# A change to a kernel

A Trainium2 kernel in raw Bass. Each change is traced through the code before it is run; then its result is given, and at the end why.

## The inputs

The reference program's inputs, by name, type and shape:

~~~text
L0_attn_x: float32 [2, 2048, 256]
L0_attn_norm_w: float32 [256]
L0_attn_in_proj_w: float32 [1024, 256]
L0_attn_conv_w: float32 [512, 4]
L0_attn_conv_b: float32 [512]
L0_attn_x_proj_w: float32 [48, 512]
L0_attn_dt_proj_w: float32 [512, 16]
L0_attn_dt_proj_b: float32 [512]
L0_attn_A_log: float32 [512, 16]
L0_attn_D: float32 [512]
L0_attn_out_proj_w: float32 [256, 512]
L0_ffn_w1_w: float32 [1024, 256]
L0_ffn_w1_s: float32 [1024]
L0_ffn_w2_w: float32 [1024, 256]
L0_ffn_w2_s: float32 [1024]
L0_ffn_h1_w: float32 [1024, 1024]
L0_ffn_h1_s: float32 [1024]
L0_ffn_h2_w: float32 [1024, 1024]
L0_ffn_h2_s: float32 [1024]
L0_ffn_w3_w: float32 [256, 1024]
L0_ffn_w3_s: float32 [256]
~~~

## The kernel

This version passes the check below. Parts that the changes do not touch are left out, as marked.

~~~python
from contextlib import ExitStack
import concourse.bass as bass
from concourse import mybir
ALU = mybir.AluOpType
ACT = mybir.ActivationFunctionType
AX = mybir.AxisListType
F32 = mybir.dt.float32
F32R = mybir.dt.float32r
I32 = mybir.dt.int32
P = 128
T = 256
TT = T // P
# ... lines 13 to 15 left out
class Steps:
    def __init__(self, sem, names):
        self.sem, self.names = sem, list(names)
        self.per_chunk = len(self.names)
    def at(self, chunk, name):
        return chunk * self.per_chunk + (2 * self.per_chunk + self.names.index(name) + 1)
    def piece(self, chunk, index):
        return chunk * (16 * self.per_chunk) + index * 16 + (2 * self.per_chunk + 1) * 16
def build(nc, x, in_proj, x_proj, dt_proj, out_proj, w1, w2, h1, h2, w3, cols, w3_s, out):
    B, L, DM = x.shape
    R, DI = dt_proj.shape
    N = (x_proj.shape[1] - R) // 2
    HID = w1.shape[1]
    CONV = 4
    DT, KM, HM = DI // P, DM // P, HID // P
# ... lines 31 to 33 left out
    at, col_at = 0, {}
# ... lines 35 to 42 left out
    with ctx:
        def sb(name, shape, dt=F32):
            return ctx.enter_context(nc.sbuf_tensor(name, shape, dt))
        def pb(name, shape):
            return ctx.enter_context(nc.psum_tensor(name, shape, F32))
# ... lines 48 to 56 stand in the diff
        w_h1 = sb("w_h1", [P, HM, HID], F32R)
        w_h2 = sb("w_h2", [P, HM, HID], F32R)
        w_3 = sb("w_3", [P, HM, DM], F32R)
        s_3 = sb("s_3", [P, DM])
        col = sb("col", [P, COLS])
# ... lines 62 to 85 stand in the diff
        xt = sb("xt", [P, TT, DM])
        o = sb("o", [P, TT, DM])
        x1_both = sb("x1", [P, 2, TT, DM])
# ... lines 89 to 103 left out
        STAGES = [(w, src, k) for w, src, n in ((w_1, w1, KM), (w_2, w2, KM), (w_h1, h1, HM), (w_h2, h2, HM))
                  for k in range(n)] + [(w_3, w3, k) for k in range(0, HM, SC // DM)]
        inexact = sb("inexact", [1, 1])
        some_inexact = sb("some_inexact", [1, 1], I32)
# ... lines 108 to 115 stand in the diff
            return col[:, col_at[name] + i:col_at[name] + i + n]
# ... lines 117 to 127 stand in the diff
                        ["hi1_1", "lo1_1", "hi2_1", "lo2_1", "out", "stats", "aggr", "w", "n1", "n2", "r",
# ... lines 129 to 146 stand in the diff
        tail_pool = Steps(sem("tail_pool"), ["lo0_0"])
# ... lines 148 to 153 stand in the diff
        end_piece_in = Steps(sem("end_piece_in"), range(END_PIECES))
        end_piece_used = Steps(sem("end_piece_used"), range(END_PIECES))
        cols_in = sem("cols_in")
        small_in = sem("small_in")
        late_in = sem("late_in")
        stage_in = [sem(f"stage_in{i}") for i in range(3)]
        stage_hi = sem("stage_hi")
        stage_marked = sem("stage_marked")
# ... lines 162 to 168 stand in the diff
        staging = [Rw[:, i * HM // 2:(i + 1) * HM // 2, :].rearrange("p a b -> p (a b)") for i in range(2)]
        staging.append(x1_both[:, :, :, :].rearrange("p i t d -> p (i t d)"))
        counts = fP[0][0:1, :, :].rearrange("p a b -> p (a b)")
        def start(eng, *steps):
            for s in steps:
                eng.sem_inc(s.sem, 2 * s.per_chunk)
# ... lines 175 to 187 left out
        HALVES = 2 * N
# ... lines 189 to 193 left out
        def slot(par, n):
            return (n + par) % 3
# ... lines 196 to 210 stand in the diff
                    return tail_vec, c - 1, "xf_lo"
                if name == "w3":
                    return end_vec, c - 2, "out"
                if name.startswith("h2"):
                    return end_act, c - 2, name
                if name.startswith("h1"):
                    return tail_act, c - 1, name
                return (tail_act if name[0] == "a" else tail_vec), c - 1, f"{name[0]}{2 * int(name[1:]) + 1}"
            assert len(USES) % 2 == 1
            at = USES.index(use) - 2
            while at >= 0:
                of_end = USES[at] == "w3" or USES[at].startswith("h2")
                if end if of_end else tail:
                    return reader(c, USES[at])
                at -= 2
            return reader(c - 1, USES[at + len(USES)])
        block = ctx.enter_context(nc.Block())
        @block.sync
        def _(sp):
            start(sp, xh_in, xt_in, out_stored, tail_piece_in, end_piece_in)
            sp.sem_inc(tail_piece_in.sem, 30 * TAIL_PIECES)
            sp.sem_inc(end_piece_in.sem, 30 * END_PIECES)
            sp.dma_start(xh[:, :, :], x_in[0]).then_inc(xh_in.sem, 16)
# ... lines 234 to 242 stand in the diff
            def load_stage(s):
                w, src, k = STAGES[s]
# ... lines 245 to 304 left out
            sp.wait_ge(out_stored.sem, out_stored.at(CHUNKS - 1, "landed"))
# ... lines 306 to 324 stand in the diff
                    pool.wait_ge(head_vec.sem, head_vec.at(h, "res"))
                    pool.wait_ge(head_act.sem, head_act.at(h, "l"))
                    pool.tensor_tensor(X[hp][:, :, :], X[hp][:, :, :], e_sp[:, :, :],
                                       ALU.add).then_inc(head_pool.sem, 1)
                if hs == 29:
                    pool.wait_ge(head_vec.sem, head_vec.at(h, "delta"))
# ... lines 331 to 339 left out
            def end_step(g, gp, hs):
                if hs == 0:
                    low_half(tail_act, g, "hi1_0").then_inc(end_pool.sem, 1)
                if hs == 12:
                    low_half(end_act, g, "hi2_0").then_inc(end_pool.sem, 1)
            def body(c, par, scan=False, head=False, tail=False, end=False, prepare=False,
# ... lines 346 to 368 stand in the diff
                    mm = pe.matmul(dst, lhs(i), rhs(i), start=(i == 0), stop=(i == k - 1))
                return mm
            def split_products(dst, w, cols_, hi, lo, k, used, landed, chunk, piece):
                for i in range(k):
                    if piece is None:
                        pe.matmul(dst, w[:, i, cols_], hi[:, i, :], start=(i == 0), stop=False)
                        mm = pe.matmul(dst, w[:, i, cols_], lo[:, i, :], start=False, stop=(i == k - 1))
                    else:
# ... lines 377 to 380 left out
                        mm = pe.matmul(dst, part, lo[:, i, :].bitcast(F32), start=False, stop=(i == k - 1))
                        if i % 2 == 1:
                            mm.then_inc(used.sem, 1)
                if piece is not None:
# ... lines 385 to 413 stand in the diff
                                              ident[:, :])
                    mm.then_inc(head_pe.sem, 1)
                if 10 <= hs < 14:
                    q = hs - 10
                    if q == 0:
                        pe.wait_ge(head_act.sem, head_act.at(h, "hT"))
                        pe.wait_ge(head_act.sem, head_act.at(h - 1, "v1"))
                    else:
                        pe.wait_ge(head_act.sem, head_act.at(h, ("hT", "u0", "u1")[q - 1]))
                    for d in range(2):
                        m = 2 * q + d
                        mm = products(hP[(q + 1) % 2][:, d, :], lambda k: w_in[:, k, m * P:(m + 1) * P],
                                      lambda k: hT[:, k, :], KM)
                    mm.then_inc(head_pe.sem, 1)
                if hs == 20:
                    pe.wait_ge(head_act.sem, head_act.at(h, "z0"))
                    products(hP[1][0:XC, 0, :], lambda k: w_x[:, k, :], lambda k: uc[hp][:, k, :],
                             DT).then_inc(head_pe.sem, 1)
# ... lines 432 to 443 stand in the diff
                    pe.wait_ge(tail_vec.sem, tail_vec.at(f, "xf_lo"))
                steps, chunk, reader = last_reader(f + 1, name)
                pe.wait_ge(steps.sem, steps.at(chunk, reader))
                for t in range(2):
                    m = 2 * i + t
                    mm = split_products(ring(1 - fp, name)[:, t, :], (w_1, w_2)[which], slice(m * P, (m + 1) * P),
# ... lines 450 to 469 left out
            def last_product(g, gp, stream, tail):
# ... lines 471 to 486 left out
                if stream:
                    pe.wait_ge(end_piece_used.sem, end_piece_used.at(g, END_PIECES - 1))
                    mm = pe.nop()
# ... lines 490 to 495 stand in the diff
                    for t in range(TT):
# ... lines 497 to 503 stand in the diff
                    for k in range(KM):
                        for t in range(TT):
                            mm = pe.transpose(ring(1 - fp, "xfT")[:, k, t * P:(t + 1) * P],
# ... lines 507 to 520 left out
            def end_step(g, gp, hs, tail):
# ... lines 522 to 526 left out
                if hs == 14:
                    with pe.If(some_lo[0] != 0):
                        last_product(g, gp, True, tail)
                    with pe.Else():
                        last_product(g, gp, False, tail)
            def body(c, par, scan=False, head=False, tail=False, end=False, prepare=False,
# ... lines 533 to 547 stand in the diff
                        tail_step(c - 1, 1 - par, hs)
                    if head:
# ... lines 550 to 552 left out
                    for s in stages_at(c, hs - 1):
                        pe.wait_ge(stage_marked, s + 1)
                        for i in range(2):
                            mm = pe.matmul(counts, ones[:, :], staging[s % 3][:, i * 2 * T:(i + 1) * 2 * T],
# ... lines 557 to 560 left out
                        some_lo[0] = pe.value_load(some_inexact[0:1, 0:1], min_val=0, max_val=1)
# ... lines 562 to 568 stand in the diff
            act.wait_ge(A_made, 1)
            act.mul(A[:, :], A[:, :], -1.0).then_inc(A_made, 1)
            act.wait_ge(A_made, 2)
            def round_stage(s):
                w, src, k = STAGES[s]
# ... lines 574 to 602 stand in the diff
                                       scale=sm[:, r, t:t + 1], bias=sm[:, r + 1, t:t + 1])
                return a
            def head_step(h, hp, hs):
                if hs in (3, 5):
                    i, src, w = (1, 0, "w") if hs == 3 else (2, 6, "w2")
# ... lines 608 to 617 left out
                    act.wait_ge(head_pe.sem, head_pe.at(h, "hT"))
# ... lines 619 to 627 left out
                if hs == 13:
                    act.wait_ge(head_act.sem, head_act.at(h, "u1"))
                    act.wait_ge(tail_pe.sem, tail_pe.at(h - 2, "out"))
                    for d in range(DT):
                        a = act.activation(uc[hp][:, d, :], u_ext[:, d, CONV - 1:], ACT.Identity,
                                           scale=c_("conv_w", d * CONV + CONV - 1), bias=c_("conv_b", d))
# ... lines 634 to 644 stand in the diff
                        a = act.activation(delta[hp][:, d, :], hP[q][:, i, :], ACT.Relu, bias=c_("dt_b", d))
                    a.then_inc(head_act.sem, 1)
# ... lines 647 to 653 stand in the diff
                if head:
                    act.wait_ge(head_vec.sem, head_vec.at(h, "tap2"))
                    act.activation(uc[hp][:, :, :], uc[hp][:, :, :], ACT.Silu).then_inc(head_act.sem, 1)
                    act.wait_ge(head_pe.sem, head_pe.at(h, "z0"))
                    act.activation(z[hp][:, 0:2, :], hP[1][:, :, :], ACT.Silu).then_inc(head_act.sem, 1)
                if tail:
                    act.wait_ge(tail_act.sem, tail_act.at(f, f"a{HM - 1}"))
                    for i in range(2):
                        half = slice(i * HM // 2, (i + 1) * HM // 2)
                        act.activation(Rw[:, half, :], Rw[:, half, :], ACT.Silu).then_inc(tail_act.sem, 1)
                if head:
                    act.wait_ge(head_pe.sem, head_pe.at(h, "z1"))
# ... lines 666 to 685 stand in the diff
                    if hs == 15:
                        act.wait_ge(end_pool.sem, end_pool.at(f - 1, "lo2_0"))
                        act.wait_ge(end_vec.sem, end_vec.at(f - 1, "lo2_1"))
# ... lines 689 to 696 left out
                    act.wait_ge(end_pe.sem, end_pe.at(f - 1, "w3"))
# ... lines 698 to 717 left out
            def end_step(g, gp, hs):
# ... lines 719 to 733 left out
                if hs == 18:
                    act.wait_ge(end_vec.sem, end_vec.at(g, "nmr"))
                    normed(o, o, fsm, 3).then_inc(end_act.sem, 1)
            def body(c, par, scan=False, head=False, tail=False, end=False, prepare=False,
# ... lines 738 to 749 stand in the diff
                        tail_step(c - 1, 1 - par, hs)
                    if head:
                        head_step(c + 1, 1 - par, hs)
                    if hs == 19:
                        silus(c + 1, 1 - par, c - 1, 1 - par, head, tail)
                    for s in stages_at(c, hs):
                        round_stage(s)
# ... lines 757 to 768 stand in the diff
                n = SC // src.shape[1]
# ... lines 770 to 780 left out
            def stats(steps, c, names, src, stat, mv, w):
# ... lines 782 to 788 left out
                a.then_inc(steps.sem, 1)
                dve.wait_ge(steps.sem, steps.at(c, names[1]))
# ... lines 791 to 811 stand in the diff
                    stats(head_vec, h, ("x_stats", "x_aggr"), xh, hstat, hmv, hsm[:, 0, :])
                if hs == 4:
                    r1 = mr[hp][:, 0, :]
# ... lines 815 to 840 left out
                if hs in (14, 15, 16):
# ... lines 842 to 844 left out
                    else:
                        dve.wait_ge(head_vec.sem, head_vec.at(h, f"tap{k - 1}"))
                    for d in range(DT):
# ... lines 848 to 860 stand in the diff
                                      ALU.add, ALU.add).then_inc(head_vec.sem, 1)
                    dve.wait_ge(head_vec.sem, head_vec.at(h, "t1"))
                    dve.tensor_tensor(X[hp][:, :, :], e_sp[:, :, :], X[hp][:, :, :],
# ... lines 864 to 875 left out
            def split_input(f, fp):
                dve.wait_ge(tail_act.sem, tail_act.at(f, "xf_hi"))
                dve.wait_ge(end_pe.sem, end_pe.at(f - 1, "w3"))
# ... lines 879 to 894 stand in the diff
                        a = dve.scalar_tensor_tensor(o[:, t, :], xt[:, t, :], mr[fp][:, 0, t:t + 1],
                                                     ring(1 - fp, "out")[:, t, :], ALU.mult, ALU.add)
                    a.then_inc(tail_vec.sem, 1)
                    dve.wait_ge(tail_vec.sem, tail_vec.at(f, "o_mul"))
                    for t in range(TT):
                        a = dve.tensor_scalar(o[:, t, :], o[:, t, :], mr[fp][:, 1, t:t + 1], None, ALU.add)
# ... lines 901 to 917 stand in the diff
                if 16 <= hs < 20:
                    i = hs - 16
                    if 2 * i == HM // 2 and head:
                        dve.wait_ge(head_pe.sem, head_pe.at(f + 2, "z1"))
# ... lines 922 to 932 left out
                    dve.wait_ge(end_pe.sem, end_pe.at(f - 1, "w3"))
                    split_high(tail_vec, f, "gated1", tail_vec, "hi0_1")
            def end_step(g, gp, hs):
# ... lines 936 to 940 left out
                    dve.wait_ge(end_pe.sem, end_pe.at(g, "w3"))
                    dve.tensor_tensor(o[:, :, :], ring(gp, "w3")[:, :, :],
                                      s_3[:, None, :].broadcast_to([P, TT, DM]), ALU.mult).then_inc(end_vec.sem, 1)
# ... lines 944 to 949 left out
                if hs == 19:
                    dve.wait_ge(end_act.sem, end_act.at(g, "norm"))
                    dve.tensor_tensor(x1[gp][:, :, :], x1[gp][:, :, :], o[:, :, :], ALU.add).then_inc(end_vec.sem, 1)
            def body(c, par, scan=False, head=False, tail=False, end=False, prepare=False,
# ... lines 954 to 966 stand in the diff
                        end_step(c - 2, par, hs)
                    if tail:
# ... lines 969 to 982 left out
def kernel(**inputs):
# ... lines 984 to 989 left out
    A, F = "L0_attn_", "L0_ffn_"
# ... lines 991 to 1011 left out
~~~

## The check

Each version is built for the chip and then run in the instruction-level simulator with its race detector on. The run must end, and the outputs must be finite and agree with the reference within bounds. A version can fail by a data race, a semaphore race, a deadlock, NaN or inf, wrong values, a read of memory that it has not written, or a refusal by the build. The simulator fills memory that was never written with NaN and refuses most reads of bytes that still belong to an earlier tile. The race detector takes semaphore waits and drains, with what follows from them, as order. Queue order serves between TensorE's matmuls and transposes, except in the row-tile case below; on another engine it does not order a compute instruction's write after an earlier compute instruction's read, whatever the distance. It also counts as data races, when nothing orders them, two engines on one PSUM bank and 32-partition quadrant, reads included; two matmuls from different row tiles of one tiling mode into one bank and quadrant; and two Pool instructions in which different Q7 cores both read or both write the same 16 partitions, the cores being counted from each operand's start partition. A wait on an engine's compute instruction covers its earlier compute instructions. Most reads of SBUF or PSUM bytes last written under another tensor's name are refused, padding included.

## Change 1, to the kernel above

~~~diff
--- before.py
+++ after.py
@@ -48,9 +48,10 @@
         def sem(name):
             return ctx.enter_context(nc.semaphore(name))
         w_in = sb("w_in", [P, KM, 2 * DI])
-        XC = 4 * N + R
+        AT_DT, AT_C = 2 * 32, 3 * 32
+        XC = AT_C + N
         w_x = sb("w_x", [P, DT, XC])
-        w_dt = sb("w_dt", [XC, DI])[4 * N:XC, :]
+        w_dt = sb("w_dt", [AT_DT + R, DI])[AT_DT:AT_DT + R, :]
         w_out = sb("w_out", [P, DT, DM])
         w_1 = sb("w_1", [P, KM, HID], F32R)
         w_2 = sb("w_2", [P, KM, HID], F32R)
@@ -62,24 +63,25 @@
         A = sb("A", [P, DT * N])
         ident = sb("ident", [P, P])
         ones = sb("ones", [P, 1])
-        pick = sb("pick", [4 * N, 2 * N], F32R)
         xh = sb("xh", [P, TT, DM])
         u_ext = sb("u_ext", [P, DT, CONV - 1 + T])
         uc = [sb(f"uc{i}", [P, DT, T]) for i in range(2)]
         z = [sb(f"z{i}", [P, DT, T]) for i in range(2)]
         delta = [sb(f"delta{i}", [P, DT, T]) for i in range(2)]
         X = [sb(f"X{i}", [P, DT, T]) for i in range(2)]
-        BC = [sb(f"BC{i}", [4 * N, T], F32R) for i in range(2)]
+        xdbl = sb("xdbl", [XC, T])
+        CT = [sb(f"CT{i}", [P, TT, N]) for i in range(2)]
         e_sp = sb("e_sp", [P, DT, T])
         hn = e_sp[:, 0:2, :]
         hT = e_sp[:, 2:4, :]
-        dtx = e_sp[4 * N:XC, 3, :]
+        dtx = xdbl[AT_DT:AT_DT + R, :]
         hstat = sb("hstat", [P, TT, 6])
         hmv = sb("hmv", [P, TT, 2])
         hsm = sb("hsm", [P, 14, TT])
-        dA = [sb(f"dA{i}", [P, DT, T]) for i in range(2)]
-        Bs = sb("Bs", [P, T])
-        Cs = sb("Cs", [P, T])
+        LOADS, PER_LOAD = 8, N // 8
+        Bs = sb("Bs", [P, 2, PER_LOAD, T])
+        b_rows = nc.dram_tensor("b_rows", [2, N * T], F32, kind="Internal")
+        acc = sb("acc", [P, TT, DI])
         S = [sb(f"S{i}", [P, DT, T]) for i in range(3)]
         gate = sb("gate", [P, 1])
         carry = sb("carry", [P, N, DT])
@@ -108,8 +110,8 @@
         LAYER_PIECES = HM * HM // 2
         TAIL_PIECES = 2 * HM + LAYER_PIECES
         END_PIECES = LAYER_PIECES + TT * HM
-        yP = pb("yP", [P, DT, T])
-        bP = [pb(f"bP{i}", [P, 2, T]) for i in range(2)]
+        dA = [pb(f"dA{i}", [P, 2, T]) for i in range(2)]
+        sT = [pb(f"sT{i}", [P, DI]) for i in range(TT)]
         hP = [pb(f"hP{i}", [P, 2, T]) for i in range(2)]
         fP = [pb(f"fP{i}", [P, 2, T]) for i in range(2)]
         def c_(name, i, n=1):
@@ -117,11 +119,12 @@
         head_vec = Steps(sem("head_vec"),
                          ["x_stats", "x_aggr", "w", "n1", "n2", "r1", "q1", "q2", "w2", "nmr1",
                           "m1", "m2", "r2", "r12", "nmr12", "halo", "tap0", "tap1", "tap2",
-                          "bc_hi", "bc_lo", "t1", "res", "delta"])
+                          "t1", "res", "delta"])
         scan_vec = Steps(sem("scan_vec"),
-                         [f"{k}{n}" for n in range(N) for k in ("s0_", "s1_", "s2_", "s3_", "carry", "g")])
+                         [f"{k}{n}" for n in range(N) for k in ("d01_", "d23_")])
+        acc_vec = Steps(sem("acc_vec"), [f"y{t}_{n}" for n in range(N) for t in range(TT)])
         tail_vec = Steps(sem("tail_vec"),
-                         ["y_d", "yz", "o_mul", "o_add", "o_stats", "o_aggr", "o_w", "o_n1", "o_n2",
+                         ["y_d0", "y_d1", "yz", "o_mul", "o_add", "o_stats", "o_aggr", "o_w", "o_n1", "o_n2",
                           "o_r", "o_nmr", "x1", "x_stats", "x_aggr", "x_w", "x_n1", "x_n2", "x_r",
                           "x_nmr", "xf_lo"] + [f"b{m}" for m in range(HM)] + ["gated0", "gated1", "hi0_1", "lo0_1"])
         end_vec = Steps(sem("end_vec"),
@@ -129,18 +132,17 @@
                          "nmr", "sum"])
         head_act = Steps(sem("head_act"),
                          ["ln1", "ex1", "ln2", "ex2", "hn", "hT", "u0", "u1", "cbase", "silu", "z0", "z1",
-                          "dtx", "v0", "v1", "e", "l"])
-        scan_act = Steps(sem("scan_act"),
-                         [f"{k}{n}" for n in range(N) for k in ("b", "e0_", "e1_", "e2_", "e3_", "c")])
+                          "dtx", "v0", "v1", "e", "ct", "l"])
+        decay_act = Steps(sem("decay_act"), [f"{k}{n}" for n in range(N) for k in ("e01_", "e23_")])
+        carry_act = Steps(sem("carry_act"), [f"h{n}" for n in range(N)])
         tail_act = Steps(sem("tail_act"),
                          ["o_ln", "o_ex", "o_norm", "x_ln", "x_ex", "xf", "xf_hi"] + [f"a{m}" for m in range(HM)]
                          + ["silu0", "silu1", "hi0_0"] + [f"h1_{m}" for m in range(HM)] + ["gelu1_0", "hi1_0", "gelu1_1"])
         end_act = Steps(sem("end_act"), [f"h2_{m}" for m in range(HM)] + ["gelu2_0", "hi2_0", "gelu2_1", "ln", "ex", "norm"])
-        head_pe = Steps(sem("head_pe"), ["hT", "u0", "u1", "z0", "z1", "xp", "d0", "d1"])
-        bcast_pe = Steps(sem("bcast_pe"), [f"b{n}" for n in range(N)])
-        sum_pe = Steps(sem("sum_pe"), [f"y{n}" for n in range(N)])
+        head_pe = Steps(sem("head_pe"), ["hT", "u0", "u1", "z0", "z1", "xp", "d0", "d1", "cT"])
+        turn_pe = Steps(sem("turn_pe"), [f"t{t}_{n}" for n in range(N) for t in range(TT)])
         tail_pe = Steps(sem("tail_pe"),
-                        ["out", "xfT"] + [f"{branch}{i}" for i in range(HM // 2) for branch in "ab"] + [f"h1_{m}" for m in range(HM)])
+                        ["yT0", "yT1", "out", "xfT"] + [f"{branch}{i}" for i in range(HM // 2) for branch in "ab"] + [f"h1_{m}" for m in range(HM)])
         end_pe = Steps(sem("end_pe"), [f"h2_{m}" for m in range(HM)] + ["w3"])
         head_pool = Steps(sem("head_pool"), ["log1p", "X"])
         scan_pool = Steps(sem("scan_pool"), [f"dBu{n}" for n in range(N)])
@@ -148,6 +150,8 @@
         end_pool = Steps(sem("end_pool"), ["lo1_0", "lo2_0"])
         xh_in = Steps(sem("xh_in"), ["dma"] * 15 + ["landed"])
         xt_in = Steps(sem("xt_in"), ["dma"] * 15 + ["landed"])
+        b_stored = Steps(sem("b_stored"), ["dma"] * 15 + ["landed"])
+        b_in = Steps(sem("b_in"), range(LOADS))
         out_stored = Steps(sem("out_stored"), ["dma"] * 15 + ["landed"])
         tail_piece_in = Steps(sem("tail_piece_in"), range(TAIL_PIECES))
         tail_piece_used = Steps(sem("tail_piece_used"), range(TAIL_PIECES))
@@ -162,7 +166,7 @@
         stage_counted = sem("stage_counted")
         flag_set = sem("flag_set")
         ident_made = sem("ident_made")
-        pick_made = sem("pick_made")
+        gaps_clear = sem("gaps_clear")
         A_made = sem("A_made")
         carry_clear = sem("carry_clear")
         SMALL, LATE = 5, 2
@@ -196,15 +200,17 @@
         def slot_before(c, par, n):
             for m in range(n - 1, -1, -1):
                 if slot(par, m) == slot(par, n):
-                    return c, f"y{m}"
+                    return c, m
             for m in range(N - 1, -1, -1):
                 if slot(1 - par, m) == slot(par, n):
-                    return c - 1, f"y{m}"
-        USES = (["out"] + [f"h2_{m}" for m in range(HM)] + ["xfT", "w3"] + [f"{branch}{i}" for i in range(HM // 2) for branch in "ab"] + [f"h1_{m}" for m in range(HM)])
+                    return c - 1, m
+        USES = (["yT0", "yT1", "h2_0", "h2_1", "out"] + [f"h2_{m}" for m in range(2, HM)] + ["xfT", "w3"] + [f"{branch}{i}" for i in range(HM // 2) for branch in "ab"] + [f"h1_{m}" for m in range(HM)])
         def ring(par, use):
             return fP[(par + USES.index(use)) % 2]
         def last_reader(c, use, tail=True, end=True):
             def reader(c, name):
+                if name[:2] == "yT":
+                    return tail_vec, c - 1, f"y_d{name[2]}"
                 if name == "out":
                     return tail_vec, c - 1, "o_mul"
                 if name == "xfT":
@@ -234,9 +240,10 @@
             sp.dma_start(col[:, :], cols).then_inc(cols_in, 16)
             sp.dma_start(w_in[:, :, :], in_proj.rearrange("(k p) n -> p k n", p=P)).then_inc(small_in, 16)
             xp = x_proj.rearrange("(k p) n -> p k n", p=P)
-            sp.dma_start(w_x[:, :, 4 * N:XC], xp[:, :, 0:R]).then_inc(small_in, 16)
-            sp.dma_start(w_x[:, :, 0:2 * N], xp[:, :, R:R + 2 * N]).then_inc(small_in, 16)
-            sp.dma_start(w_x[:, :, 2 * N:4 * N], xp[:, :, R:R + 2 * N]).then_inc(small_in, 16)
+            sp.wait_ge(gaps_clear, 1)
+            sp.dma_start(w_x[:, :, AT_DT:AT_DT + R], xp[:, :, 0:R]).then_inc(small_in, 16)
+            sp.dma_start(w_x[:, :, 0:N], xp[:, :, R:R + N]).then_inc(small_in, 16)
+            sp.dma_start(w_x[:, :, AT_C:XC], xp[:, :, R + N:R + 2 * N]).then_inc(small_in, 16)
             sp.dma_start(w_dt, dt_proj).then_inc(small_in, 16)
             sp.dma_start(w_out[:, :, :], out_proj.rearrange("(k p) n -> p k n", p=P)).then_inc(late_in, 16)
             sp.dma_start(s_3[:, :], w3_s.partition_broadcast(P)).then_inc(late_in, 16)
@@ -306,19 +313,23 @@
         @block.gpsimd
         def _(pool):
             start(pool, head_pool, scan_pool, tail_pool, end_pool)
+            pool.memset(w_x[:, :, :], 0.0).then_inc(gaps_clear, 1)
             pool.memset(ones[:, :], 1.0).then_inc(ident_made, 1)
             pool.memset(ident[:, :], 0.0).then_inc(ident_made, 1)
             pool.wait_ge(ident_made, 2)
             pool.affine_select(out=ident[:, :], in_=ident[:, :], compare_op=ALU.not_equal, fill=1.0,
                                base=0, pattern=[[-1, P]], channel_multiplier=1).then_inc(ident_made, 1)
             def front(c, par, n):
-                pool.wait_ge(scan_act.sem, scan_act.at(c, f"b{n}"))
+                if n % PER_LOAD == 0:
+                    pool.wait_ge(b_in.sem, b_in.piece(c, n // PER_LOAD))
                 if n == 0:
                     pool.wait_ge(head_pool.sem, head_pool.at(c, "X"))
-                before, read = slot_before(c, par, n)
-                pool.wait_ge(sum_pe.sem, sum_pe.at(before, read))
+                before, m = slot_before(c, par, n)
+                pool.wait_ge(turn_pe.sem, turn_pe.at(before, f"t{TT - 1}_{m}"))
+                pool.wait_ge(carry_act.sem, carry_act.at(before, f"h{m}"))
+                row = Bs[:, n // PER_LOAD % 2, n % PER_LOAD, :]
                 pool.tensor_tensor(S[slot(par, n)][:, :, :], X[par][:, :, :],
-                                   Bs[:, None, :].broadcast_to([P, DT, T]),
+                                   row[:, None, :].broadcast_to([P, DT, T]),
                                    ALU.mult).then_inc(scan_pool.sem, 1)
             def head_step(h, hp, hs):
                 if hs == 27:
@@ -346,23 +357,22 @@
                      seq_start=None, head_seq_start=None, j=None):
                 for hs in range(HALVES):
                     n = hs // 2
-                    if scan and hs % 2 == 0 and n + 1 < N:
-                        front(c, par, n + 1)
-                    if head and hs == HALVES - 2:
-                        front(c + 1, 1 - par, 0)
+                    if scan and hs % 2 == 1 and n + 2 < N:
+                        front(c, par, n + 2)
                     if end:
                         end_step(c - 2, par, hs)
                     if tail:
                         tail_step(c - 1, 1 - par, hs)
                     if head:
                         head_step(c + 1, 1 - par, hs)
+                    if head and hs >= HALVES - 2:
+                        front(c + 1, 1 - par, hs - (HALVES - 2))
             iterate(pool, body)
         @block.tensor
         def _(pe):
-            start(pe, head_pe, bcast_pe, sum_pe, tail_pe, end_pe, tail_piece_used, end_piece_used)
+            start(pe, head_pe, turn_pe, tail_pe, end_pe, tail_piece_used, end_piece_used)
             pe.wait_ge(ident_made, 3)
             pe.wait_ge(small_in, 16 * SMALL)
-            pe.wait_ge(pick_made, 1)
             some_lo = [None]
             def products(dst, lhs, rhs, k):
                 for i in range(k):
@@ -385,29 +395,21 @@
                     pe.wait_ge(used.sem, used.at(chunk, piece + k // 2 - 1))
                     mm = pe.nop()
                 return mm
-            def bcast(c, par, n):
-                if n == 0:
-                    pe.wait_ge(head_vec.sem, head_vec.at(c, "bc_lo"))
-                if n >= 2:
-                    pe.wait_ge(scan_act.sem, scan_act.at(c, f"c{n - 2}"))
+            def turn(c, par, n, t):
+                if t == 0:
+                    pe.wait_ge(scan_vec.sem, scan_vec.at(c, f"d23_{n}"))
+                if n > 0:
+                    pe.wait_ge(acc_vec.sem, acc_vec.at(c, f"y{t}_{n - 1}"))
                 else:
-                    pe.wait_ge(scan_act.sem, scan_act.at(c - 1, f"c{N - 2 + n}"))
-                for i, r in ((0, n), (1, N + n)):
-                    mm = pe.matmul(bP[n % 2][:, i, :], pick[:, r:r + 1].broadcast_to([4 * N, P]), BC[par][:, :],
-                                   start=True, stop=True)
-                mm.then_inc(bcast_pe.sem, 1)
-            def state_sum(c, par, n):
-                pe.wait_ge(scan_vec.sem, scan_vec.at(c, f"g{n}"))
-                if n == 0:
-                    pe.wait_ge(tail_vec.sem, tail_vec.at(c - 1, "y_d"))
-                for i in range(DT // 2):
-                    mm = pe.matmul(yP[:, 2 * i:2 * i + 2, :], ident[:, :], S[slot(par, n)][:, 2 * i:2 * i + 2, :],
-                                   start=(n == 0), stop=(n == N - 1))
-                mm.then_inc(sum_pe.sem, 1)
+                    pe.wait_ge(acc_vec.sem, acc_vec.at(c - 1, f"y{t}_{N - 1}"))
+                for d in range(DT):
+                    mm = pe.transpose(sT[t][:, d * P:(d + 1) * P], S[slot(par, n)][:, d, t * P:(t + 1) * P],
+                                      ident[:, :])
+                mm.then_inc(turn_pe.sem, 1)
             def head_step(h, hp, hs):
                 if hs == 8:
                     pe.wait_ge(head_act.sem, head_act.at(h, "hn"))
-                    pe.wait_ge(head_act.sem, head_act.at(h - 1, "v0"))
+                    pe.wait_ge(head_act.sem, head_act.at(h - 1, "ct"))
                     for k in range(KM):
                         for t in range(TT):
                             mm = pe.transpose(hP[0][:, k, t * P:(t + 1) * P], hn[:, t, k * P:(k + 1) * P],
@@ -432,12 +434,15 @@
                 if hs == 22:
                     pe.wait_ge(head_act.sem, head_act.at(h, "dtx"))
                     for q in range(2):
-                        if q == 1:
-                            pe.wait_ge(head_vec.sem, head_vec.at(h, "bc_lo"))
                         for d in range(2):
                             m = 2 * q + d
                             mm = pe.matmul(hP[q][:, d, :], w_dt[:, m * P:(m + 1) * P], dtx, start=True, stop=True)
                         mm.then_inc(head_pe.sem, 1)
+                if hs == 25:
+                    pe.wait_ge(head_act.sem, head_act.at(h, "v0"))
+                    for t in range(TT):
+                        mm = pe.transpose(hP[0][:, t, 0:XC], xdbl[:, t * P:(t + 1) * P], ident[0:XC, 0:XC])
+                    mm.then_inc(head_pe.sem, 1)
             def branch(f, fp, which, i, stream):
                 name = f"{'ab'[which]}{i}"
                 if name == "a0":
@@ -490,6 +495,16 @@
                 mm.then_inc(end_pe.sem, 1)
             def tail_step(f, fp, hs):
                 if hs == 2:
+                    for i in range(2):
+                        steps, chunk, name = last_reader(f + 1, f"yT{i}")
+                        pe.wait_ge(steps.sem, steps.at(chunk, name))
+                        for t in range(TT):
+                            pe.wait_ge(acc_vec.sem, acc_vec.at(f, f"y{t}_{N - 1}"))
+                            for d in range(2):
+                                mm = pe.transpose(ring(1 - fp, f"yT{i}")[:, d, t * P:(t + 1) * P],
+                                                  acc[:, t, (2 * i + d) * P:(2 * i + d + 1) * P], ident[:, :])
+                        mm.then_inc(tail_pe.sem, 1)
+                if hs == 4:
                     pe.wait_ge(tail_vec.sem, tail_vec.at(f, "yz"))
                     steps, chunk, name = last_reader(f + 1, "out")
                     pe.wait_ge(steps.sem, steps.at(chunk, name))
@@ -497,7 +512,7 @@
                         mm = products(ring(1 - fp, "out")[:, t, :], lambda k: z[fp][:, k, t * P:(t + 1) * P],
                                       lambda k: w_out[:, k, :], DT)
                     mm.then_inc(tail_pe.sem, 1)
-                if hs == 11:
+                if hs == 13:
                     pe.wait_ge(tail_act.sem, tail_act.at(f, "xf"))
                     steps, chunk, name = last_reader(f + 1, "xfT")
                     pe.wait_ge(steps.sem, steps.at(chunk, name))
@@ -533,15 +548,10 @@
                      seq_start=None, head_seq_start=None, j=None):
                 for hs in range(HALVES):
                     n = hs // 2
-                    if hs % 2 == 1:
-                        if scan and n + 2 < N:
-                            bcast(c, par, n + 2)
-                        if head and n + 2 >= N:
-                            bcast(c + 1, 1 - par, n + 2 - N)
-                        if scan and n > 0:
-                            state_sum(c, par, n - 1)
-                    if tail and hs == 0:
-                        state_sum(c - 1, 1 - par, N - 1)
+                    if scan and n > 0:
+                        turn(c, par, n - 1, hs % 2)
+                    if tail and n == 0:
+                        turn(c - 1, 1 - par, N - 1, hs % 2)
                     if end:
                         end_step(c - 2, par, hs, tail)
                     if tail:
@@ -562,7 +572,8 @@
             iterate(pe, body)
         @block.scalar
         def _(act):
-            start(act, head_act, scan_act, tail_act, end_act)
+            start(act, head_act, decay_act, carry_act, tail_act, end_act, b_stored, b_in)
+            act.sem_inc(b_in.sem, 30 * LOADS)
             act.wait_ge(cols_in, 16)
             act.preload_act_table_set(LN_EXP)
             act.activation(A[:, :], c_("A_log", 0, DT * N), ACT.Exp).then_inc(A_made, 1)
@@ -574,29 +585,38 @@
                 n = SC // src.shape[1]
                 act.wait_ge(stage_in[s % 3], 16 * (s // 3 + 1))
                 act.copy(w[:, k:k + n, :], staging[s % 3].rearrange("p (k n) -> p k n", k=n)).then_inc(stage_hi, 1)
-            def front(c, par, n, first):
-                if first:
-                    act.wait_ge(bcast_pe.sem, bcast_pe.at(c, f"b{n}"))
-                    if n >= 1:
-                        act.wait_ge(scan_pool.sem, scan_pool.at(c, f"dBu{n - 1}"))
-                    else:
-                        act.wait_ge(scan_pool.sem, scan_pool.at(c - 1, f"dBu{N - 1}"))
-                    act.copy(Bs[:, :], bP[n % 2][:, 0, :]).then_inc(scan_act.sem, 1)
-                    if n == 0:
-                        act.wait_ge(head_vec.sem, head_vec.at(c, "delta"))
-                for d in ((0, 1) if first else (2, 3)):
-                    if n >= 2:
-                        act.wait_ge(scan_vec.sem, scan_vec.at(c, f"s{d}_{n - 2}"))
-                    else:
-                        act.wait_ge(scan_vec.sem, scan_vec.at(c - 1, f"s{d}_{N - 2 + n}"))
-                    act.activation(dA[n % 2][:, d, :], delta[par][:, d, :], ACT.Exp,
-                                   scale=A[:, d * N + n:d * N + n + 1]).then_inc(scan_act.sem, 1)
-            def copy_C(c, n):
+            def front(c, par, n, half):
+                if half == 0 and n == 0:
+                    act.wait_ge(head_vec.sem, head_vec.at(c, "delta"))
+                read = ("d01_", "d23_")[half]
                 if n >= 1:
-                    act.wait_ge(scan_vec.sem, scan_vec.at(c, f"g{n - 1}"))
+                    act.wait_ge(scan_vec.sem, scan_vec.at(c, f"{read}{n - 1}"))
                 else:
-                    act.wait_ge(scan_vec.sem, scan_vec.at(c - 1, f"g{N - 1}"))
-                act.copy(Cs[:, :], bP[n % 2][:, 1, :]).then_inc(scan_act.sem, 1)
+                    act.wait_ge(scan_vec.sem, scan_vec.at(c - 1, f"{read}{N - 1}"))
+                for i in range(2):
+                    d = 2 * half + i
+                    a = act.activation(dA[half][:, i, :], delta[par][:, d, :], ACT.Exp,
+                                       scale=A[:, d * N + n:d * N + n + 1])
+                a.then_inc(decay_act.sem, 1)
+            def keep(c, par, n):
+                act.wait_ge(scan_vec.sem, scan_vec.at(c, f"d23_{n}"))
+                act.copy(carry[:, n, :], S[slot(par, n)][:, :, T - 1]).then_inc(carry_act.sem, 1)
+            def store_B(h, hp):
+                act.wait_ge(head_act.sem, head_act.at(h, "dtx"))
+                for q in range(LOADS):
+                    act.wait_ge(b_in.sem, b_in.piece(h - 2, q))
+                act.dma_start(b_rows[hp, :].rearrange("(n t) -> n t", n=N), xdbl[0:N, :]).then_inc(b_stored.sem, 16)
+            def load_B(h, hp, q):
+                if q == 0:
+                    act.wait_ge(b_stored.sem, b_stored.at(h, "landed"))
+                last = (q + 1) * PER_LOAD - 1 - 2 * PER_LOAD
+                if last >= 0:
+                    act.wait_ge(scan_pool.sem, scan_pool.at(h, f"dBu{last}"))
+                else:
+                    act.wait_ge(scan_pool.sem, scan_pool.at(h - 1, f"dBu{N + last}"))
+                row = b_rows[hp, q * PER_LOAD * T:(q + 1) * PER_LOAD * T]
+                act.dma_start(Bs[:, q % 2, :, :].rearrange("p n t -> p (n t)"),
+                              row.partition_broadcast(P)).then_inc(b_in.sem, 16)
             def normed(dst, src, sm, r):
                 for t in range(TT):
                     a = act.activation(dst[:, t, :], src[:, t, :], ACT.Identity,
@@ -634,11 +654,16 @@
                     a.then_inc(head_act.sem, 1)
                 if hs == 21:
                     act.wait_ge(head_pe.sem, head_pe.at(h, "xp"))
-                    act.wait_ge(tail_vec.sem, tail_vec.at(h - 2, "gated1"))
-                    act.copy(dtx, hP[1][4 * N:XC, 0, :]).then_inc(head_act.sem, 1)
+                    act.wait_ge(head_pe.sem, head_pe.at(h - 1, "cT"))
+                    act.wait_ge(b_stored.sem, b_stored.at(h - 1, "landed"))
+                    act.copy(xdbl[:, :], hP[1][0:XC, 0, :]).then_inc(head_act.sem, 1)
+                if hs == 22:
+                    store_B(h, hp)
                 if hs in (23, 24):
                     q = hs - 23
-                    act.wait_ge(head_pe.sem, head_pe.at(h, "d1"))
+                    if q == 0:
+                        act.wait_ge(tail_vec.sem, tail_vec.at(h - 2, "gated1"))
+                    act.wait_ge(head_pe.sem, head_pe.at(h, f"d{q}"))
                     for i in range(2):
                         d = 2 * q + i
                         act.activation(e_sp[:, d, :], hP[q][:, i, :], ACT.Abs, bias=c_("dt_b", d))
@@ -647,7 +672,12 @@
                 if hs == 24:
                     act.wait_ge(head_act.sem, head_act.at(h, "v1"))
                     act.activation(e_sp[:, :, :], e_sp[:, :, :], ACT.Exp, scale=-1.0).then_inc(head_act.sem, 1)
+                if hs in (24, 28):
+                    load_B(h, hp, (hs - 24) // 4)
                 if hs == 26:
+                    act.wait_ge(head_pe.sem, head_pe.at(h, "cT"))
+                    act.wait_ge(acc_vec.sem, acc_vec.at(h - 2, f"y{TT - 1}_{N - 1}"))
+                    act.copy(CT[hp][:, :, :], hP[0][:, :, AT_C:XC]).then_inc(head_act.sem, 1)
                     act.wait_ge(head_vec.sem, head_vec.at(h, "res"))
                     act.activation(e_sp[:, :, :], e_sp[:, :, :], ACT.Ln, bias=1.0).then_inc(head_act.sem, 1)
             def silus(h, hp, f, fp, head, tail):
@@ -666,20 +696,20 @@
                     act.activation(z[hp][:, 2:4, :], hP[0][:, :, :], ACT.Silu).then_inc(head_act.sem, 1)
                 act.preload_act_table_set(LN_EXP)
             def tail_step(f, fp, hs):
-                if hs in (5, 8):
-                    s, src = ("o", 0) if hs == 5 else ("x", 5)
+                if hs in (7, 10):
+                    s, src = ("o", 0) if hs == 7 else ("x", 5)
                     act.wait_ge(tail_vec.sem, tail_vec.at(f, f"{s}_w"))
                     act.activation(tsm[:, src + 1, :], tsm[:, src, :], ACT.Ln).then_inc(tail_act.sem, 1)
                     act.wait_ge(tail_act.sem, tail_act.at(f, f"{s}_ln"))
                     act.activation(tsm[:, src + 2, :], tsm[:, src + 1, :], ACT.Exp,
                                    scale=-0.5).then_inc(tail_act.sem, 1)
-                if hs == 6:
+                if hs == 8:
                     act.wait_ge(tail_vec.sem, tail_vec.at(f, "o_nmr"))
                     normed(o, o, tsm, 3).then_inc(tail_act.sem, 1)
-                if hs == 10:
+                if hs == 12:
                     act.wait_ge(tail_vec.sem, tail_vec.at(f, "x_nmr"))
                     normed(o, x1[fp], tsm, 8).then_inc(tail_act.sem, 1)
-                if hs == 12:
+                if hs == 14:
                     act.wait_ge(tail_pe.sem, tail_pe.at(f, "xfT"))
                     act.copy(xfT_hi, ring(1 - fp, "xfT")[:, :, :]).then_inc(tail_act.sem, 1)
                 if 15 <= hs < 19:
@@ -738,12 +768,16 @@
                      seq_start=None, head_seq_start=None, j=None):
                 for hs in range(HALVES):
                     n = hs // 2
-                    if scan and hs % 2 == 0:
-                        copy_C(c, n)
+                    if scan and hs % 2 == 0 and n > 0:
+                        keep(c, par, n - 1)
+                    if tail and hs == 0:
+                        keep(c - 1, 1 - par, N - 1)
+                    if scan and hs % 4 == 0 and hs < 24:
+                        load_B(c, par, 2 + hs // 4)
                     if scan and n + 1 < N:
-                        front(c, par, n + 1, hs % 2 == 0)
+                        front(c, par, n + 1, hs % 2)
                     if head and hs >= HALVES - 2:
-                        front(c + 1, 1 - par, 0, hs % 2 == 0)
+                        front(c + 1, 1 - par, 0, hs % 2)
                     if end:
                         end_step(c - 2, par, hs)
                     if tail:
@@ -757,12 +791,9 @@
             iterate(act, body)
         @block.vector
         def _(dve):
-            start(dve, head_vec, scan_vec, tail_vec, end_vec)
+            start(dve, head_vec, scan_vec, acc_vec, tail_vec, end_vec)
             dve.memset(carry[:, :, :], 0.0).then_inc(carry_clear, 1)
             dve.wait_ge(carry_clear, 1)
-            dve.wait_ge(ident_made, 3)
-            dve.tensor_tensor(pick[:, :], ident[0:4 * N, 0:2 * N], ident[0:4 * N, 2 * N:4 * N],
-                              ALU.add).then_inc(pick_made, 1)
             dve.wait_ge(cols_in, 16)
             def mark_stage(s):
                 w, src, k = STAGES[s]
@@ -791,21 +822,28 @@
                 dve.tensor_scalar(w, mv[:, :, 1], LN_EPS, None, ALU.add).then_inc(steps.sem, 1)
             def minus_mean(dst, mv, r):
                 return dve.scalar_tensor_tensor(dst, mv[:, :, 0], -1.0, r, ALU.mult, ALU.mult)
-            def back(c, par, n, first):
+            def back(c, par, n, half):
                 s = S[slot(par, n)]
-                if first:
+                if half == 0:
                     dve.wait_ge(scan_pool.sem, scan_pool.at(c, f"dBu{n}"))
-                for d in ((0, 1) if first else (2, 3)):
-                    dve.wait_ge(scan_act.sem, scan_act.at(c, f"e{d}_{n}"))
-                    dve.tensor_tensor_scan(s[:, d, :], dA[n % 2][:, d, :], s[:, d, :],
-                                           carry[:, n, d:d + 1], ALU.mult, ALU.add).then_inc(scan_vec.sem, 1)
-                if not first:
-                    dve.wait_ge(scan_vec.sem, scan_vec.at(c, f"s{DT - 1}_{n}"))
-                    dve.tensor_copy(carry[:, n, :], s[:, :, T - 1]).then_inc(scan_vec.sem, 1)
-                    dve.wait_ge(scan_vec.sem, scan_vec.at(c, f"carry{n}"))
-                    dve.wait_ge(scan_act.sem, scan_act.at(c, f"c{n}"))
-                    dve.tensor_tensor(s[:, :, :], s[:, :, :], Cs[:, None, :].broadcast_to([P, DT, T]),
-                                      ALU.mult).then_inc(scan_vec.sem, 1)
+                    dve.wait_ge(carry_act.sem, carry_act.at(c - 1, f"h{n}"))
+                dve.wait_ge(decay_act.sem, decay_act.at(c, f"{('e01_', 'e23_')[half]}{n}"))
+                for i in range(2):
+                    d = 2 * half + i
+                    a = dve.tensor_tensor_scan(s[:, d, :], dA[half][:, i, :], s[:, d, :],
+                                               carry[:, n, d:d + 1], ALU.mult, ALU.add)
+                a.then_inc(scan_vec.sem, 1)
+            def gather(c, par, n, t):
+                dve.wait_ge(turn_pe.sem, turn_pe.at(c, f"t{t}_{n}"))
+                y, w = acc[:, t, :], CT[par][:, t, n:n + 1]
+                if n == 0:
+                    dve.wait_ge(head_act.sem, head_act.at(c, "ct"))
+                    dve.wait_ge(tail_pe.sem, tail_pe.at(c - 1, "yT1"))
+                    a = dve.tensor_scalar(y, sT[t][:, :], w, None, ALU.mult)
+                else:
+                    dve.wait_ge(acc_vec.sem, acc_vec.at(c, f"y{t}_{n - 1}"))
+                    a = dve.scalar_tensor_tensor(y, sT[t][:, :], w, y, ALU.mult, ALU.add)
+                a.then_inc(acc_vec.sem, 1)
             def head_step(h, hp, hs, first):
                 if hs == 3:
                     dve.wait_ge(xh_in.sem, xh_in.at(h, "landed"))
@@ -848,13 +886,6 @@
                         a = dve.scalar_tensor_tensor(uc[hp][:, d, :], u_ext[:, d, k:k + T],
                                                      c_("conv_w", d * CONV + k), uc[hp][:, d, :], ALU.mult, ALU.add)
                     a.then_inc(head_vec.sem, 1)
-                if hs == 21:
-                    dve.wait_ge(head_act.sem, head_act.at(h, "dtx"))
-                    dve.tensor_copy(BC[hp][:, :], hP[1][0:4 * N, 0, :]).then_inc(head_vec.sem, 1)
-                    dve.wait_ge(head_vec.sem, head_vec.at(h, "bc_hi"))
-                    lo = slice(2 * N, 4 * N)
-                    dve.tensor_tensor(BC[hp][lo, :], hP[1][lo, 0, :], BC[hp][lo, :].bitcast(F32),
-                                      ALU.subtract).then_inc(head_vec.sem, 1)
                 if hs == 25:
                     dve.wait_ge(head_act.sem, head_act.at(h, "e"))
                     dve.tensor_scalar(X[hp][:, :, :], e_sp[:, :, :], 1.0, -1.0,
@@ -879,16 +910,17 @@
                 dve.tensor_tensor(xfT_lo, ring(1 - fp, "xfT")[:, :, :], xfT_hi.bitcast(F32),
                                   ALU.subtract).then_inc(tail_vec.sem, 1)
             def tail_step(f, fp, hs, head):
-                if hs == 0:
-                    dve.wait_ge(sum_pe.sem, sum_pe.at(f, f"y{N - 1}"))
-                    for d in range(DT):
-                        a = dve.scalar_tensor_tensor(uc[fp][:, d, :], uc[fp][:, d, :], c_("D", d), yP[:, d, :],
-                                                     ALU.mult, ALU.add)
-                    a.then_inc(tail_vec.sem, 1)
-                    dve.wait_ge(tail_vec.sem, tail_vec.at(f, "y_d"))
+                if hs == 2:
+                    for i in range(2):
+                        dve.wait_ge(tail_pe.sem, tail_pe.at(f, f"yT{i}"))
+                        for d in (2 * i, 2 * i + 1):
+                            a = dve.scalar_tensor_tensor(uc[fp][:, d, :], uc[fp][:, d, :], c_("D", d),
+                                                         ring(1 - fp, f"yT{i}")[:, d % 2, :], ALU.mult, ALU.add)
+                        a.then_inc(tail_vec.sem, 1)
+                    dve.wait_ge(tail_vec.sem, tail_vec.at(f, "y_d1"))
                     dve.tensor_tensor(z[fp][:, :, :], uc[fp][:, :, :], z[fp][:, :, :],
                                       ALU.mult).then_inc(tail_vec.sem, 1)
-                if hs == 4:
+                if hs == 6:
                     dve.wait_ge(xt_in.sem, xt_in.at(f, "landed"))
                     dve.wait_ge(tail_pe.sem, tail_pe.at(f, "out"))
                     for t in range(TT):
@@ -901,17 +933,17 @@
                     a.then_inc(tail_vec.sem, 1)
                     dve.wait_ge(tail_vec.sem, tail_vec.at(f, "o_add"))
                     stats(tail_vec, f, ("o_stats", "o_aggr"), o, tstat, tmv, tsm[:, 0, :])
-                if hs == 5:
+                if hs == 7:
                     dve.wait_ge(tail_act.sem, tail_act.at(f, "o_ex"))
                     newton(tail_vec, f, ("o_n1", "o_n2", "o_r"), tsm, 0, tsm[:, 3, :])
                     minus_mean(tsm[:, 4, :], tmv, tsm[:, 3, :]).then_inc(tail_vec.sem, 1)
-                if hs == 7:
+                if hs == 9:
                     dve.wait_ge(tail_act.sem, tail_act.at(f, "o_norm"))
                     dve.wait_ge(out_stored.sem, out_stored.at(f - 2, "landed"))
                     dve.tensor_tensor(x1[fp][:, :, :], xt[:, :, :], o[:, :, :], ALU.add).then_inc(tail_vec.sem, 1)
                     dve.wait_ge(tail_vec.sem, tail_vec.at(f, "x1"))
                     stats(tail_vec, f, ("x_stats", "x_aggr"), x1[fp], tstat, tmv, tsm[:, 5, :])
-                if hs == 9:
+                if hs == 11:
                     dve.wait_ge(tail_act.sem, tail_act.at(f, "x_ex"))
                     newton(tail_vec, f, ("x_n1", "x_n2", "x_r"), tsm, 5, tsm[:, 8, :])
                     minus_mean(tsm[:, 9, :], tmv, tsm[:, 8, :]).then_inc(tail_vec.sem, 1)
@@ -954,13 +986,26 @@
                      seq_start=None, head_seq_start=None, j=None):
                 if seq_start is not None:
                     with dve.If(seq_start):
+                        dve.wait_ge(carry_act.sem, carry_act.at(c - 1, f"h{N - 1}"))
                         dve.memset(carry[:, :, :], 0.0).then_inc(carry_clear, 1)
                     with dve.Else():
                         dve.memset(gate[:, :], 0.0).then_inc(carry_clear, 1)
                     dve.wait_ge(carry_clear, j + 2)
                 for hs in range(HALVES):
+                    n = hs // 2
                     if scan:
-                        back(c, par, hs // 2, hs % 2 == 0)
+                        back(c, par, n, hs % 2)
+                    if hs % 2 == 0:
+                        if scan and n >= 2:
+                            gather(c, par, n - 2, 1)
+                        if tail and n == 0:
+                            gather(c - 1, 1 - par, N - 2, 1)
+                    else:
+                        if scan and n >= 1:
+                            gather(c, par, n - 1, 0)
+                        if tail and n == 0:
+                            gather(c - 1, 1 - par, N - 1, 0)
+                            gather(c - 1, 1 - par, N - 1, 1)
                     if tail and hs == 15:
                         split_input(c - 1, 1 - par)
                     if end:
~~~

### Trace

1. Hunks in order.
- Layout: `XC = AT_C + N`; `w_x` is resized; `pick`, `BC`, `Cs` and the SBUF `dA` go. `xdbl`, `CT`, a four-row `Bs`, the DRAM tensor `b_rows` and `acc` arrive.
- PSUM: `yP` and `bP` are replaced by `dA` and `sT`.
- Steps: new `acc_vec`, `decay_act`, `carry_act`, `turn_pe`, `b_stored`, `b_in`, and the plain semaphore `gaps_clear`; the lists of `head_vec`, `head_act`, `head_pe`, `scan_vec`, `tail_vec` and `tail_pe` change.
- `USES` gains `yT0`, `yT1`.
- SP: `w_x` loads follow a Pool memset.
- Pool: `front` runs two ahead and reads `Bs` rows.
- PE: `turn`, `cT`, `yT`; `out` and `xfT` move later.
- ACT: `front`, `keep`, `store_B`, `load_B`, `ct`; tail steps move by two.
- DVE: `back`, `gather`, two-part `y_d`, a new wait before the carry memset.

2. Space and shapes. The 32 stages (`hs` up to 29 plus `HALVES - 2`) and `hs < 24` with `2 + hs // 4` reaching 7 fit N = 16, so PER_LOAD = 2, XC = 112 and T = 256. PSUM is `dA` 2 banks, `sT` 2 (DI = 512), `hP` 2, `fP` 2: eight in all. SBUF shrinks: `dA` 8 KiB, `BC` 2 KiB and the old `Bs`/`Cs` 2 KiB leave, while `Bs` 4 KiB, `acc` 4 KiB, `xdbl` 1 KiB and small pieces come.

3. Are the gap columns of `w_x` written? `pool.memset(w_x[:, :, :], 0.0).then_inc(gaps_clear, 1)` runs first and SP waits on it, so rows 16 to 63 of the product are zeros. `w_dt` and `dtx` both start at partition 64. SMALL still counts five loads.

4. PSUM order. `dA[half]` is written by ACT after `scan_vec` d01/d23 of n-1 and read by DVE after `decay_act`. `sT[t]` is written after `acc_vec` y{t}_{n-1} and read after `turn_pe`. In each DVE instruction one tensor input is in PSUM and the other in SBUF; the scalar is a [P,1] operand. `hP[0]` takes `cT` after `v0`, and the next `hT` waits for `ct`. d0 and d1 follow `dtx`, which ACT issues after its reads for z0 and z1. These close.

5. Does the ring still rotate? The `h2` spacing implied by the order puts HM at 8, giving 29 uses, odd. yT0 falls back to the earlier `h1_6`, yT1 to `h1_7`, h2_0 to `y_d0`, and `out` to `h2_0`. Each lands on the same parity of `fP`. The new reader branch supplies `tail_vec, c - 1`.

6. Slots of S. For par = 1 the last slots are n=14 in 0 and n=15 in 1; the next chunk's n=0 is slot 0 and n=1 is slot 1. Pool's `front(c+1, 1)` at hs 31 therefore waits for `t1_15` and `h15` of c, issued in the next body at PE hs 1 and ACT hs 0. Can that hang? PE hs 1 needs y1_14, which DVE issues at hs 0 after `back(c+1, 0, 0)`; that needs dBu0, already released by PE's t1_14 at hs 31. ACT issues `keep` before its `load_B` wait on dBu1. No cycle appears in the printed lines; the end steps of PE at hs 0 are left out.

7. Carry. ACT writes `carry[:, n, :]` after d23_n; the next scan waits `carry_act.at(c - 1, f"h{n}")`. The memset first waits for h15. At c = 0 that value is -16 + 32 + 15 + 1 = 32, supplied by `start`. This holds.

8. `acc`, `CT`, `xdbl`. Gather n = 0 waits `yT1` of the previous chunk before overwriting `acc`; later gathers wait their predecessor. The issue order y1_{n-2}, y0_{n-1} agrees with the list. `CT[hp]` waits for y1_15 of h-2. `xdbl` waits for cT and for the store of h-1, and `e_sp` keeps its `gated1` wait at hs 23. The store to `b_rows[hp]` waits for all eight loads of h-2.

9. `b_in` counts. The start is 16 + 240 = 256; `piece(0, 0)` = 272 and `piece(0, 1)` = 288. Each load adds 16. The first pair is `load_B` q=0 at hs 24 and q=1 at hs 28.

10. Question: does anything keep q=1 from being issued before q=0 has landed? q=0 waits `b_stored` and dBu13 of h-1; q=1 waits dBu15 of h-1 (last = -1). For h = 0 both Pool waits are met by the initial increments. Between the two, no ACT line waits on `b_in` for q=0. ACT's other work at hs 24 to 28 waits on nothing that needs the load: Pool first waits on it in `front(c + 1, 1 - par, 0)`, at hs 30. Both loads can be in flight on `b_in`.

11. The same recurs inside a chunk. q=2 waits dBu1, which needs piece 0 but not piece 1, so q=1 and q=2 overlap. q=3 waits dBu3, which needs piece 1 but not piece 2; the last, q=7, waits dBu11, which needs piece 5, not piece 6. Two loads may always be pending.

12. What meets Pool's wait for 272? Sixteen increments from q=0, sixteen from q=1, or a mixture. The Trainium skill's DMA page states that completion is not FIFO per issuing engine, and that two DMAs in flight on one semaphore can fill each other's count, so each in-flight slot needs its own. Both coming from the ACT queue does not repair this. `Bs[:, 0]` can then be read before q=0 has landed. The data consequence follows from the same fault: the semaphore does not identify the load.

13. Could the existing piece semaphores show the scheme to be accepted? Their issue lines are left out, so how many of those are in flight is unseen. `stage_in`, with three staging buffers, has three semaphores; `xh_in`, `xt_in` and `out_stored` carry one transfer per chunk. `b_stored` is safe: its landing is waited for before the next store.

14. Remaining places. Tail steps: DVE 6, 7, 9, 11 against ACT 7, 8, 10, 12, then PE 13 and ACT 14, run in producing order. `tail_vec` and `tail_pe` names follow issue order. Removing the DVE wait on `ident_made` leaves no printed DVE reader of `ident`.

15. Weighing. The one open fault is the shared `b_in` with two loads in flight, present from the first pair. The forecast is a semaphore race on that wait, with stale `Bs` data as its consequence. The doubt is whether the detector takes DMAs of one queue as ordered, as the unseen streaming lines might rely on.

Verdict before the run: it fails with a semaphore race (chance of passing: 40 in 100).

### Result

The version failed with a semaphore race.

~~~text
SemaphoreRace: Pool (I-1346) waits for semaphore $121 b_in >= 272, which can be met by Activation (I-10942) (incremented it to 272) and also by Activation (I-10951) (incremented it to 288): on hardware the wait may pass after either.
~~~

## Trying a fix

Step 10 found it: Pool's I-1346 is the `b_in` wait for `piece(0, 0)`, 272. I-10942 and I-10951 are likely loads 0 and 1, whose increments reach 272 and 288; nothing orders the second after the first. Each load must therefore wait for its predecessor.

~~~diff
--- before.py
+++ after.py
@@ -610,4 +610,5 @@
                 if q == 0:
                     act.wait_ge(b_stored.sem, b_stored.at(h, "landed"))
+                act.wait_ge(b_in.sem, b_in.piece(h, q - 1))
                 last = (q + 1) * PER_LOAD - 1 - 2 * PER_LOAD
                 if last >= 0:
~~~

Every load's increment now follows the full landing of the one before, so Pool's waits and those in `store_B` each have one possible last increment. For load 0 of chunk 0, `piece(0, -1)` is 256, which the start supplies; for later chunks it is load 7 of the chunk before. ACT waits only for a DMA already issued, so no cycle arises. The doubt is a second fault in unprinted ring or streaming lines. Chance of passing: 80 in 100.

The patched version passed the check.

The run confirms that chaining the loads removes the race in the simulator; the patched version was not run on a chip. It cures the fault but adds more order than needed: two loads into the two halves of `Bs` can no longer overlap. "Each load must therefore wait for its predecessor" is too strong: a semaphore for each half, `q % 2`, would also order the counts, since `dBu` gates a half's next load. `b_stored` needs no mending.

## Why change 1 failed

The deciding rule is in the Trainium skill's DMA page: completion is not FIFO per issuing engine, and two DMAs in flight can fill each other's count on one semaphore. The message applies the same rule.

Before the change no DMA filled `Bs`: ACT copied it from `bP` and signalled with `scan_act`.

A chip could read stale data: by the DMA page, q=1's increments can fill the count while part of `Bs[:, 0]` is stale (not run).

The trace in hindsight. The trace's forecast was right. Steps 9 to 12 decided it, and their counts and `dBu` gates recount exactly. Step 10 leans partly on left-out ACT lines for later chunks; step 6 on left-out PE end steps; step 13 on unseen issue lines; step 5 infers HM as 8 from the `h2` spacing, and no printed line states it. Step 4 is wrong in one detail that does not matter here: `gather` at n = 0 is a `tensor_scalar` whose only tensor input is `sT[t]` in PSUM, with no second one in SBUF. The closing doubt is settled for these loads: the message shows that sharing ACT's queue does not order the increments of the second load after those of the first. The patched version shows no second fault in the simulator, so the other places that the trace went through passed the check as well.

To carry over. When a change puts successive DMAs on one semaphore and a wait takes the count of an earlier one rather than the total of all, find the wait that gates each new load and ask whether it proves that the previous load on the same semaphore has landed; if not, give each in-flight buffer its own semaphore, or make each load wait for the one before and give up their overlap.
